# A change to a kernel

A Trainium2 kernel in raw Bass. Each change is traced through the code before it is run; then its result is given, and at the end why.

## The inputs

From the reference program:

~~~python
kernel_name = 'mk_xattn_ffn_d2_seqx_r8_77e9d5'
~~~

The reference program's inputs, by name, type and shape:

~~~text
x: float32 [4, 256, 256]
itok_BxS_13_99985: int32 [4, 256]
ctx_2048: float32 [4, 256, 256]
L0_ffn_weight: bfloat16 [256, 256]
L1_xattn_Wq: float32 [256, 256]
L1_xattn_bq: float32 [256]
L1_xattn_Wkv: float32 [256, 512]
L1_xattn_bkv: float32 [512]
L1_xattn_Wp: float32 [256, 256]
L1_xattn_bp: float32 [256]
L1_ffn_weight: float32 [256, 256]
L1_ffn_bias: float32 [256]
~~~

## The kernel

This version passes the check below. Parts that the changes do not touch are left out, as marked.

~~~python
from contextlib import ExitStack
import concourse.bass as bass
from concourse import mybir
P = 128
F32 = mybir.dt.float32
BF16 = mybir.dt.bfloat16
I16 = mybir.dt.int16
I32 = mybir.dt.int32
ALU = mybir.AluOpType
ACT = mybir.ActivationFunctionType
AX = mybir.AxisListType
EPS = 1e-5
ROUND = 1.5 * 2.0 ** 23
E4M3_MAX = 448.0
E4M3_MIN_NORMAL = 2.0 ** -6
E4M3_ROUND = 1.5 * 2.0 ** 20
LN255 = 5.541263545158426
VOCAB = 12500
PARTS = 3
def build(nc, x, tok, ctx_in, w8, wq, bq, wkv, bkv, wp, bp, wt, bt, out):
    T = x.shape[0] * x.shape[1]
    D = x.shape[2]
    NT = T // P
    NK = ctx_in.shape[0] * ctx_in.shape[1]
    KT = NK // P
    E = ctx_in.shape[0]
    C = D // P
    H = 16
    HD = D // H
    NP = H // 2
    PER = VOCAB // E
    SCALE = 1.0 / HD ** 0.5
# ... lines 33 to 37 left out
    with ExitStack() as st:
        def sb(name, shape, dt=F32):
            return st.enter_context(nc.sbuf_tensor(name, shape, dt))
        def sem(name):
            return st.enter_context(nc.semaphore(name))
        xs = sb("xs", [P, NT, D])
# ... lines 44 to 52 left out
        w8_s = sb("w8_s", [P, C, D], BF16)
        wt_s = sb("wt_s", [P, C, D])
        bkv_b = sb("bkv_b", [P, 2 * D])
        bq_b = sb("bq_b", [P, D])
        bp_b = sb("bp_b", [P, D])
        bt_b = sb("bt_b", [P, D])
        identf = sb("identf", [P, P])
        identb = sb("identb", [P, P], BF16)
        onesf = sb("onesf", [P, P])
        half = sb("half", [P, NT])
        kv = sb("kv", [P, KT, 2 * D])
        kmax = sb("kmax", [P, KT, H])
        kscale = sb("kscale", [P, KT, H])
        kinv = sb("kinv", [P, KT, H])
        kq = sb("kq", [P, KT, H, HD])
        krest = sb("krest", [P, KT, H, HD])
        ksplit = sb("ksplit", [P, KT * H, 4, HD], BF16)
        keysT = sb("keysT", [P, H, NK], BF16)
        vmax = sb("vmax", [P, D])
# ... lines 72 to 110 left out
        G = 2
        NG = NT // G
# ... lines 113 to 119 left out
        qscale = sb("qscale", [P, NT, H])
        qinv = sb("qinv", [P, NT, H])
        qint = ksplit[:, :, :, :].rearrange("p (t h) s d -> p t h (s d)", h=H)
        qT = kv[:, :, :].bitcast(BF16).rearrange("p t (j q) -> p t j q", q=P)
        nmax = sb("nmax", [P, 4])
        ebias = sb("ebias", [P, 4])
        qcur = sb("qcur", [P, H])
        prob = sb("prob", [P, 2, NK], I16)
        probT = sb("probT", [P, 2, KT, P], BF16)
        lsum = sb("lsum", [P, NT, H])
        linv = sb("linv", [P, H])
# ... lines 131 to 133 left out
        ps = st.enter_context(nc.psum_tensor("ps", [P, 8, 512], F32))
        Z = ps[:, 0:2, :].rearrange("p a (e d) -> p (a e) d", d=D)
        Y = ps[:, 2:4, :].rearrange("p a (e d) -> p (a e) d", d=D)
        TRB = [4, 5]
        KVB = [6, 7]
        NS = 3
        T_all = ps[:, 6, :].bitcast(BF16)
        PV = ps[:, 7, 0:D]
# ... lines 142 to 145 left out
        consts = sem("consts")
# ... lines 147 to 165 left out
        s_full, bias_ready, exp_done = sem("s_full"), sem("bias_ready"), sem("exp_done")
        t_full, t_used_d, t_used_a, pv_done = sem("t_full"), sem("t_used_d"), sem("t_used_a"), sem("pv_done")
        st3, rstd3, h3_ready = sem("st3"), sem("rstd3"), sem("h3_ready")
        h3T_full, h3T_ready, q_full, qraw_ready = sem("h3T_full"), sem("h3T_ready"), sem("q_full"), sem("qraw_ready")
        qinv_ready, qn_ready, qint_ready = sem("qinv_ready"), sem("qn_ready"), sem("qint_ready")
        qT_full, qT_a, qT_d, qcur_ready = sem("qT_full"), sem("qT_a"), sem("qT_d"), sem("qcur_ready")
        att_ready, attT_full, attT_ready, proj_full = sem("att_ready"), sem("attT_full"), sem("attT_ready"), sem("proj_full")
        st4, rstd4, h4_ready, h4T_full, h4T_ready = sem("st4"), sem("rstd4"), sem("h4_ready"), sem("h4T_full"), sem("h4T_ready")
        tern_full, x3b_ready, x4b_ready, x4_ready = sem("tern_full"), sem("x3b_ready"), sem("x4b_ready"), sem("x4_ready")
        max_ready, keysT2, scaled_wp = sem("max_ready"), sem("keysT2"), sem("scaled_wp")
        stored = sem("stored")
        def dve_moves(u):
            return u % 8 in (0, 2, 4, 6, 7)
        DM = sum(dve_moves(u) for u in range(H))
        AM = H - DM
        def moved(eng, t, u):
            if dve_moves(u):
                eng.wait_ge(t_used_d, t * DM + sum(dve_moves(i) for i in range(u + 1)))
            else:
                eng.wait_ge(t_used_a, t * AM + sum(not dve_moves(i) for i in range(u + 1)))
        def key_bank(j):
            return 6 if j < 4 else 4 + j % 2
        block = st.enter_context(nc.Block())
        @block.sync
        def _(sp):
            for g in range(2):
                sp.dma_start(ctx[:, 4 * g:4 * g + 4, :], ctx_v[:, 4 * g:4 * g + 4, :]).then_inc(ld_ctx[g], 16)
            sp.dma_start(wkv_s[:, :, :], wkv.rearrange("(c p) n -> p c n", p=P)).then_inc(ld_wkv, 16)
            sp.dma_start(w8_s[:, :, :], w8.rearrange("(c p) n -> p c n", p=P)).then_inc(ld_w8, 16)
            sp.dma_start(wt_s[:, :, :], wt.rearrange("(c p) n -> p c n", p=P)).then_inc(ld_wt, 16)
# ... lines 196 to 204 left out
        def _(pool):
            n = [0]
            def step(ins):
                n[0] += 1
                ins.then_inc(pool_done, 1)
                pool.wait_ge(pool_done, n[0])
            g = nc.gpsimd
            g.memset(identf[:, :], 0.0).then_inc(consts, 1)
            g.memset(identb[:, :], 0.0).then_inc(consts, 1)
            g.memset(onesf[:, :], 1.0).then_inc(consts, 1)
            g.memset(half[:, :], -0.5).then_inc(consts, 1)
            pool.wait_ge(consts, 4)
            for m in (identf, identb):
                g.affine_select(out=m[:, :], in_=m[:, :], compare_op=ALU.not_equal, fill=1.0, base=0,
                                pattern=[[-1, P]], channel_multiplier=1).then_inc(idents, 1)
            g.memset(ksplit[:, :, PARTS, :], 0.0).then_inc(consts, 1)
            g.memset(keysT[:, :, :].bitcast(F32), 0.0).then_inc(consts, 1)
            def inverse_root(mean, var, ve, rs, nm, h, signal):
                step(g.tensor_scalar(ve, var, EPS, None, ALU.add))
                step(g.tensor_tensor(rs, ve, h, ALU.pow))
                step(g.tensor_tensor(nm, mean, rs, ALU.mult))
                g.tensor_scalar(nm, nm, -1.0, None, ALU.mult).then_inc(signal, 1)
            pool.wait_ge(stats_ready, 1)
            inverse_root(mv[:, :, 0], mv[:, :, 1], vareps[:, :], rstd[:, :], nmr[:, :], half[:, :], rstd_ready)
            def keys_and_values(s):
                kk = kv[:, :, 0:D].rearrange("p r (h d) -> p r h d", d=HD)
                def wide(a):
                    return a[:, :, :].unsqueeze(3).broadcast_to([P, KT, H, HD])
                if s == 0:
                    pool.wait_ge(kinv_ready, 1)
                    g.tensor_tensor(kq[:, :, :, :], kk, wide(kinv), ALU.mult).then_inc(kn_ready, 1)
                if s == 1:
                    pool.wait_ge(kround, 1)
                    g.tensor_tensor(krest[:, :, :, :], kq[:, :, :, :], wide(kscale), ALU.mult).then_inc(kd_ready, 1)
                k3 = krest[:, :, :, :].rearrange("p r h d -> p (r h) d")
                if s == 2:
                    pool.wait_ge(khi, 1)
                    g.tensor_tensor(k3, k3, ksplit[:, :, 0, :], ALU.subtract).then_inc(krest1, 1)
                if s == 3:
                    pool.wait_ge(kmid, 1)
                    g.tensor_tensor(k3, k3, ksplit[:, :, 1, :], ALU.subtract).then_inc(krest2, 1)
                if s == 4:
                    pool.wait_ge(vinv_ready, 1)
                    g.tensor_tensor(vq[:, :, :], kv[:, :, D:2 * D],
                                    vinv[:, :].unsqueeze(1).broadcast_to([P, KT, D]), ALU.mult).then_inc(vn_ready, 1)
            for s in range(NT):
                if s < 5:
                    keys_and_values(s)
                pool.wait_ge(st2, s + 1)
                inverse_root(mv[:, s, 0:1], mv[:, s, 1:2], vareps[:, s:s + 1], rstd[:, s:s + 1],
                             nmr[:, s:s + 1], half[:, 0:1], rstd2)
            for g8 in range(NG):
                pool.wait_ge(o8_ready, g8 + 1)
                xg = xs[:, G * g8:G * g8 + G, :].rearrange("p t d -> p (t d)")
                g.tensor_tensor(xg, xg, o8[:, g8 % 2, :], ALU.add).then_inc(x2_ready, 1)
            def norms(signal_in, n_in, lo, hi, signal):
                pool.wait_ge(signal_in, n_in)
                inverse_root(mv[:, lo:hi, 0], mv[:, lo:hi, 1], vareps[:, lo:hi], rstd[:, lo:hi],
                             nmr[:, lo:hi], half[:, 0:hi - lo], signal)
            for k in range(2):
                norms(st3, k + 1, k * NT // 2, (k + 1) * NT // 2, rstd3)
            pool.wait_ge(qinv_ready, 1)
            g.tensor_tensor(qraw[:, NT // 2:, :, :], qraw[:, NT // 2:, :, :],
                            qinv[:, NT // 2:, :].unsqueeze(3).broadcast_to([P, NT // 2, H, HD]),
                            ALU.mult).then_inc(qn_ready, 1)
            def exp_bias(t, u):
                i = t * H + u
                pool.wait_ge(max_ready, i + 1)
                if i >= 4:
                    pool.wait_ge(exp_done, i - 3)
                g.tensor_scalar(ebias[:, u % 4:u % 4 + 1], nmax[:, u % 4:u % 4 + 1], qcur[:, u:u + 1],
                                LN255, ALU.mult, ALU.add).then_inc(bias_ready, 1)
            for t in range(NT):
                if t >= 1:
                    pool.wait_ge(bias_ready, t * H)
                step(g.tensor_copy(qcur[:, :], qscale[:, t, :]))
                for u in range(H):
                    exp_bias(t, u)
            pool.wait_ge(ld_b, 48)
            for t in range(NT):
                step(g.tensor_tensor(xs[:, t, :], xs[:, t, :], bp_b[:, :], ALU.add))
            pool.sem_inc(x3b_ready, 1)
            for g2 in range(NG):
                norms(st4, g2 + 1, G * g2, G * g2 + G, rstd4)
                for t in range(G * g2, G * g2 + G):
                    last = g.tensor_tensor(x4[:, t, :], xs[:, t, :], bt_b[:, :], ALU.add)
                last.then_inc(x4b_ready, 1)
        @block.scalar
        def _(act):
            a = nc.scalar
            act.dma_start(xs[:, :, :], x_v).then_inc(ld_x, 16)
            act.dma_start(tokens[:, :], tok_v).then_inc(ld_tok, 16)
            act.dma_start(bkv_b[:, :], bkv.partition_broadcast(P)).then_inc(ld_bkv, 16)
            for g in range(2):
                act.wait_ge(ctxT_full, 2 * g + 2)
                a.copy(ctxT[:, 1, 512 * g:512 * g + 512], ps[:, 2 * g + 1, :]).then_inc(ctxT_a, 1)
            act.wait_ge(rstd_ready, 1)
            for t in range(NT):
                a.activation(hs[:, t, :], xs[:, t, :], ACT.Identity, bias=nmr[:, t:t + 1],
                             scale=rstd[:, t:t + 1]).then_inc(h_ready, 1)
            def copy_hT(t):
                act.wait_ge(hT_full, t + 1)
                if t >= 2:
                    act.wait_ge(z_full, t - 1)
                a.copy(hT[:, t % 2, 0:C, :], ps[:, TRB[0], 0:D].rearrange("p (c q) -> p c q", c=C)).then_inc(hT_ready, 1)
            def copy_guT(t):
                act.wait_ge(guT_full, t + 1)
                if t >= 2:
                    act.wait_ge(y_full, t - 1)
                a.copy(guT[:, t % 2, :, :], ps[:, TRB[1], 0:D].rearrange("p (c q) -> p c q", c=C)).then_inc(guT_ready, 1)
            def second_norm(t):
                act.wait_ge(rstd2, t + 1)
                a.activation(hs[:, t, :], xs[:, t, :], ACT.Identity, bias=nmr[:, t:t + 1],
                             scale=rstd[:, t:t + 1]).then_inc(h2_ready, 1)
            def key_parts(s):
                k3 = krest[:, :, :, :].rearrange("p r h d -> p (r h) d")
                for i, (need, done) in enumerate(((kd_ready, khi), (krest1, kmid), (krest2, klo))):
                    if s == 3 + i:
                        act.wait_ge(need, 1)
                        a.copy(ksplit[:, :, i, :], k3).then_inc(done, 1)
            def copy_keys(j):
                if j == 0:
                    act.wait_ge(consts, 6)
                act.wait_ge(keysT_full, j + 1)
                a.copy(keysT[0:64, 2 * j, :], ps[0:64, key_bank(j), :].bitcast(BF16)).then_inc(keysT_ready, 1)
            copy_hT(0)
            for s in range(NT + 1):
                if s >= 1:
                    copy_guT(s - 1)
                if s + 1 < NT:
                    copy_hT(s + 1)
                if s < NT:
                    act.wait_ge(z_sel, s + 1)
                    if s >= 2:
                        act.wait_ge(gu_ready, s - 1)
                    a.activation(sig[:, s % 2, :], zsel[:, s % 2, :], ACT.Sigmoid).then_inc(sig_ready, 1)
                if s == NT:
# ... lines 342 to 350 left out
            for j in range(4, NP):
                copy_keys(j)
            act.wait_ge(hinv_ready, 1)
            def scale_ft(g):
                if g >= 2:
                    act.wait_ge(h8_ready, g - 1)
                a.activation(ft[:, g % 2, :], hs[:, G * g:G * g + G, :].rearrange("p t d -> p (t d)"), ACT.Copy,
                             scale=hinv[:, 0:1]).then_inc(ft_ready, 1)
            scale_ft(0)
            for g in range(NG):
                if g + 1 < NG:
                    scale_ft(g + 1)
                act.wait_ge(h8T_full, g + 1)
                a.copy(h8T[:, g % 2, :, :].rearrange("p c q -> p (c q)"),
                       ps[:, 6 + g % 2, :].bitcast(BF16)[:, 0:G * D]).then_inc(h8T_ready, 1)
                act.wait_ge(o8_full, g + 1)
                if g >= 2:
                    act.wait_ge(x2_ready, g - 1)
                a.activation(o8[:, g % 2, :], ps[:, g % 2, :], ACT.Copy, scale=sab[:, 0:1]).then_inc(o8_ready, 1)
            def third_norm(t):
                act.wait_ge(rstd3, 1 + t // (NT // 2))
                a.activation(hs[:, t, :], xs[:, t, :], ACT.Identity, bias=nmr[:, t:t + 1],
                             scale=rstd[:, t:t + 1]).then_inc(h3_ready, 1)
            def copy_group(g, full, dst, bank, free_after, signal):
                act.wait_ge(full, g + 1)
                if g >= 2:
                    act.wait_ge(free_after, g - 1)
                a.copy(dst[:, g % 2, :, :].rearrange("p c q -> p (c q)"), ps[:, bank, :]).then_inc(signal, 1)
            for t in range(G):
                third_norm(t)
            for g in range(NG):
                if g + 1 < NG:
                    for t in range(G * (g + 1), G * (g + 2)):
                        third_norm(t)
                copy_group(g, h3T_full, hT, g, q_full, h3T_ready)
            for t in range(0, NT, 2):
                act.wait_ge(qT_full, t + 1)
                a.copy(qT[:, t, :, :].rearrange("p j q -> p (j q)"), ps[:, t, :].bitcast(BF16)).then_inc(qT_a, 1)
            def head_exp(t, u):
                act.wait_ge(bias_ready, t * H + u + 1)
                i = t * H + u
                if i >= 2:
                    act.wait_ge(t_full, i - 1)
                a.activation(prob[:, u % 2, :], ps[:, 2 * (i % NS):2 * (i % NS) + 2, :].rearrange("p a n -> p (a n)"),
                             ACT.Exp, bias=ebias[:, u % 4:u % 4 + 1], scale=qscale[:, t, u:u + 1],
                             accum_out=lsum[:, t, u:u + 1]).then_inc(exp_done, 1)
            def head_move(t, u):
                if not dve_moves(u):
                    i = t * H + u
                    act.wait_ge(t_full, i + 1)
                    if i >= 2:
                        act.wait_ge(pv_done, i - 1)
                    a.copy(probT[:, u % 2, :, :].rearrange("p k q -> p (k q)"),
                           T_all.bitcast(I16)).then_inc(t_used_a, 1)
            for t in range(NT):
                for u in range(H):
                    head_exp(t, u)
                    if u >= 1:
                        head_move(t, u - 1)
                    elif t >= 1:
                        head_move(t - 1, H - 1)
            head_move(NT - 1, H - 1)
            def fourth_norm(t):
                act.wait_ge(rstd4, 1 + t // G)
                a.activation(hs[:, t, :], xs[:, t, :], ACT.Identity, bias=nmr[:, t:t + 1],
                             scale=rstd[:, t:t + 1]).then_inc(h4_ready, 1)
            for g in range(NG):
                copy_group(g, attT_full, attT, g, proj_full, attT_ready)
                if g >= 1:
                    for t in range(G * (g - 1), G * g):
# ... lines 421 to 428 left out
        def _(dve):
            v = nc.vector
            n = [0]
            def step(ins):
                n[0] += 1
                ins.then_inc(dve_done, 1)
                dve.wait_ge(dve_done, n[0])
# ... lines 436 to 465 left out
            def wide_wait():
                wide_uses[0] += 1
                dve.wait_ge(wide_full, wide_uses[0])
            def wide_free(ins):
                ins.then_inc(wide_used, 1)
                dve.wait_ge(wide_used, wide_uses[0])
            def fp8_round(t, e, q, signal):
                step(v.tensor_scalar(e.bitcast(I32), t.bitcast(I32), 0x7F800000, None, ALU.bitwise_and))
                step(v.tensor_scalar(e, e, E4M3_MIN_NORMAL, E4M3_ROUND, ALU.max, ALU.mult))
                step(v.tensor_tensor(t, t, e, ALU.add))
                v.tensor_tensor(q, t, e, ALU.subtract).then_inc(signal, 1)
            def background(s):
# ... lines 478 to 498 left out
                if s == 3:
                    wide_wait()
                    wide_free(v.tensor_reduce(w1[:, 0:1], ps[0:1, 7, 0:P], AX.X, ALU.max))
                    v.tensor_scalar(w1[:, 1:2], w1[:, 0:1], 1.0 / E4M3_MAX, 1e-12, ALU.mult, ALU.max).then_inc(w_ready, 1)
                if s == 4:
                    wide_wait()
# ... lines 505 to 508 left out
                if s == 5:
# ... lines 510 to 512 left out
                    dve.wait_ge(vn_ready, 1)
                    v.tensor_scalar(vals[:, :, :], vq[:, :, :], ROUND, ROUND, ALU.add, ALU.subtract).then_inc(vals_ready, 1)
                if s == 6:
                    dve.wait_ge(ld_wt, 16)
# ... lines 517 to 534 left out
            def largest_h(t):
                dve.wait_ge(h2_ready, t + 1)
                v.tensor_reduce(hmax[:, t:t + 1], hs[:, t, :], AX.X, ALU.max,
                                apply_absolute_value=True).then_inc(hmax_ready, 1)
            def add_experts(t):
                dve.wait_ge(y_full, t + 1)
                for e in range(E):
                    step(v.scalar_tensor_tensor(xs[:, t, :], Y[:, e, :], mask[:, e, t:t + 1], xs[:, t, :],
                                                ALU.mult, ALU.add))
                step(v.bn_stats(stats[:, t, :], xs[:, t, :]))
                v.bn_aggr(mv[:, t, :], stats[:, t, :]).then_inc(st2, 1)
            def copy_keys(j):
                if j == 0:
                    dve.wait_ge(consts, 6)
                dve.wait_ge(keysT_full, j + 1)
                v.tensor_copy(keysT[64:128, 2 * j + 1, :], ps[64:128, key_bank(j), :].bitcast(BF16)).then_inc(keysT2, 1)
            for s in range(NT + 1):
                if s < NT:
                    zs = zsel[:, s % 2, :]
                    dve.wait_ge(z_full, s + 1)
                    step(v.tensor_scalar(zs, Z[:, 0, :], mask[:, 0, s:s + 1], None, ALU.mult))
                    for e in range(1, E):
                        ins = v.scalar_tensor_tensor(zs, Z[:, e, :], mask[:, e, s:s + 1], zs, ALU.mult, ALU.add)
# ... lines 558 to 560 left out
                    dve.wait_ge(z_sel, s + 1)
                    v.tensor_tensor(zz[:, s % 2, :], zs, zs, ALU.mult).then_inc(dve_done, 1)
                    n[0] += 1
                    dve.wait_ge(sig_ready, s + 1)
                    dve.wait_ge(dve_done, n[0])
                    if s >= 2:
                        dve.wait_ge(guT_full, s - 1)
                    v.tensor_tensor(gu[:, s % 2, :], zz[:, s % 2, :], sig[:, s % 2, :], ALU.mult).then_inc(gu_ready, 1)
                if s >= NT - 1:
                    copy_keys(2 * (s - NT + 1))
# ... lines 571 to 582 left out
            dve.wait_ge(hmax_ready, NT)
            v.tensor_reduce(hmax1[:, :], hmax[:, :], AX.X, ALU.max).then_inc(hmax_ready, 1)
            wide_wait()
            wide_free(v.tensor_reduce(h1[:, 0:1], ps[0:1, 7, 0:P], AX.X, ALU.max))
            v.tensor_scalar(h1[:, 1:2], h1[:, 0:1], 1.0 / E4M3_MAX, 1e-12, ALU.mult, ALU.max).then_inc(hmax_ready, 1)
            wide_wait()
            wide_free(v.tensor_copy(hscale[:, :], ps[:, 7, 0:1]))
            v.tensor_tensor(sab[:, :], hscale[:, :], w8scale[:, :], ALU.mult)
            v.reciprocal(hinv[:, :], hscale[:, :]).then_inc(hinv_ready, 1)
            for g0 in range(0, NG, 2):
                pair = (g0, g0 + 1)
# ... lines 594 to 612 left out
            def q_stats(g):
                dve.wait_ge(x2_ready, g + 1)
                for t in range(G * g, G * g + G):
                    v.bn_stats(stats[:, t, :], xs[:, t, :]).then_inc(dve_done, 1)
                n[0] += G
                dve.wait_ge(dve_done, n[0])
                for t in range(G * g, G * g + G):
                    last = v.bn_aggr(mv[:, t, :], stats[:, t, :])
                return last
# ... lines 622 to 627 left out
            for g in range(NG):
                dve.wait_ge(q_full, g + 1)
                v.tensor_tensor(qraw[:, G * g:G * g + G, :, :].rearrange("p t h d -> p t (h d)"),
                                ps[:, 4 + g, :].rearrange("p (t d) -> p t d", d=D), bq_g,
                                ALU.add).then_inc(qraw_ready, 1)
            dve.wait_ge(qraw_ready, NG)
            step(v.tensor_reduce(qmax[:, :, :], qraw[:, :, :, :], AX.X, ALU.max, apply_absolute_value=True))
            step(v.tensor_scalar(qscale[:, :, :], qmax[:, :, :], SCALE / 127.0, 1e-8, ALU.mult, ALU.max))
            step(v.reciprocal(qinv[:, :, :], qscale[:, :, :]))
            v.tensor_scalar(qinv[:, :, :], qinv[:, :, :], SCALE, None, ALU.mult).then_inc(qinv_ready, 1)
            dve.wait_ge(qinv_ready, 1)
            h2 = NT // 2
# ... lines 640 to 645 left out
                for i in range(PARTS):
                    last = v.tensor_scalar(ksplit[:, half_no * h2 * H:(half_no + 1) * h2 * H, i, :],
                                           qraw[:, part, :, :].rearrange("p t h d -> p (t h) d"), ROUND, ROUND,
                                           ALU.add, ALU.subtract)
                last.then_inc(qint_ready, 1)
            for t in range(1, NT, 2):
                dve.wait_ge(qT_full, t + 1)
                v.tensor_copy(qT[:, t, :, :].rearrange("p j q -> p (j q)"), ps[:, t, :].bitcast(BF16)).then_inc(qT_d, 1)
            def head_max(t, u):
                i = t * H + u
                dve.wait_ge(s_full, i + 1)
                if i >= 4:
                    dve.wait_ge(bias_ready, i - 3)
                v.tensor_reduce(nmax[:, u % 4:u % 4 + 1],
                                     ps[:, 2 * (i % NS):2 * (i % NS) + 2, :].rearrange("p a n -> p (a n)"),
                                     AX.X, ALU.max, negate=True).then_inc(max_ready, 1)
            def head_move(t, u):
                if dve_moves(u):
                    i = t * H + u
                    dve.wait_ge(t_full, i + 1)
                    if i >= 2:
                        dve.wait_ge(pv_done, i - 1)
                    v.tensor_copy(probT[:, u % 2, :, :].rearrange("p k q -> p (k q)"),
                                  T_all.bitcast(I16)).then_inc(t_used_d, 1)
            def divide(t):
                dve.wait_ge(exp_done, (t + 1) * H)
                step(v.reciprocal(linv[:, :], lsum[:, t, :]))
                dve.wait_ge(pv_done, (t + 1) * H)
                v.tensor_tensor(att[:, t, :].rearrange("p (h d) -> p h d", d=HD),
                                PV.rearrange("p (h d) -> p h d", d=HD),
                                linv[:, :].unsqueeze(2).broadcast_to([P, H, HD]), ALU.mult).then_inc(att_ready, 1)
            for t in range(NT):
                for u in range(H):
                    head_max(t, u)
                    if u >= 2:
                        head_move(t, u - 2)
                    elif t >= 1:
                        head_move(t - 1, H - 2 + u)
                    if u == 2 and t >= 1:
                        divide(t - 1)
            head_move(NT - 1, H - 2)
            head_move(NT - 1, H - 1)
            divide(NT - 1)
            dve.wait_ge(x3b_ready, 1)
            for g in range(NG):
                dve.wait_ge(proj_full, g + 1)
                xg = xs[:, G * g:G * g + G, :].rearrange("p t d -> p (t d)")
                step(v.tensor_tensor(xg, ps[:, 4 + g, :], xg, ALU.add))
                for t in range(G * g, G * g + G):
                    v.bn_stats(stats[:, t, :], xs[:, t, :]).then_inc(dve_done, 1)
                n[0] += G
                dve.wait_ge(dve_done, n[0])
                for t in range(G * g, G * g + G):
                    last = v.bn_aggr(mv[:, t, :], stats[:, t, :])
                last.then_inc(st4, 1)
            for g in range(NG):
                dve.wait_ge(tern_full, g + 1)
                dve.wait_ge(x4b_ready, g + 1)
                xg = x4[:, G * g:G * g + G, :].rearrange("p t d -> p (t d)")
                v.tensor_tensor(xg, ps[:, 4 + g, :], xg, ALU.add).then_inc(x4_ready, 1)
        @block.tensor
        def _(pe):
# ... lines 708 to 726 left out
            def expert_hT(t):
                pe.wait_ge(h_ready, t + 1)
                if t >= 1:
                    pe.wait_ge(hT_ready, t)
                for c in range(C):
                    last = m.transpose(ps[:, TRB[0], c * P:(c + 1) * P], hs[:, t, c * P:(c + 1) * P], identf[:, :])
                last.then_inc(hT_full, 1)
            def expert_product(bank, lhs, full):
                for b in range(2):
                    for c in range(C):
                        last = m.matmul(ps[:, bank + b, :], lhs[:, c, :], ctxT[:, c, 512 * b:512 * b + 512],
                                        start=(c == 0), stop=(c == C - 1))
                last.then_inc(full, 1)
            def background(s):
# ... lines 741 to 756 left out
                if s == 3:
                    pe.wait_ge(w_ready, 2)
                    pe.wait_ge(wide_used, 3)
                    m.matmul(ps[:, 7, 0:1], onesf[0:1, :], w1[:, 1:2], start=True, stop=True).then_inc(wide_full, 1)
                if s == 4:
                    pe.wait_ge(w_ready, 3)
# ... lines 763 to 770 left out
                    pe.wait_ge(wide_used, 5)
                    for c in range(C):
                        for i in range(C):
                            last = m.transpose(ps[:, 7, i * D + c * P:i * D + (c + 1) * P],
                                               wtern[:, c, i * P:(i + 1) * P], identf[:, :])
                    last.then_inc(wide_full, 1)
            def keys_pair(j):
                if j == 0:
                    pe.wait_ge(klo, 1)
                    pe.wait_ge(consts, 6)
                elif j == 4:
                    pe.wait_ge(hT_ready, NT)
                    pe.wait_ge(guT_ready, NT)
                elif j < 4 or j >= 6:
                    done = j if j < 4 else j - 1
                    pe.wait_ge(keysT_ready, done)
                    pe.wait_ge(keysT2, done)
                for r in range(KT):
                    last = m.transpose(ps[:, key_bank(j), :].bitcast(BF16)[:, r * P:(r + 1) * P], k4[:, r, j, :], identb[:, :])
                last.then_inc(keysT_full, 1)
            k4 = ksplit[:, :, :, :].rearrange("p (r j a) s d -> p r j (a s d)", r=KT, a=2)
            def expert_gu(t):
                pe.wait_ge(gu_ready, t + 1)
                if t >= 1:
                    pe.wait_ge(guT_ready, t)
                for c in range(C):
                    last = m.transpose(ps[:, TRB[1], c * P:(c + 1) * P], gu[:, t % 2, c * P:(c + 1) * P], identf[:, :])
                last.then_inc(guT_full, 1)
# ... lines 799 to 824 left out
            pe.wait_ge(hmax_ready, NT + 2)
            m.matmul(ps[:, 7, 0:1], onesf[0:1, :], h1[:, 1:2], start=True, stop=True).then_inc(wide_full, 1)
            pe.wait_ge(wide_used, 8)
            for g in range(NG):
# ... lines 829 to 847 left out
            def turn_group(g, src, bank, need, full):
                pe.wait_ge(need, G * g + G)
                for t in range(G * g, G * g + G):
                    for c in range(C):
                        k = (t % G) * C + c
                        last = m.transpose(ps[:, bank, k * P:(k + 1) * P], src[:, t, c * P:(c + 1) * P], identf[:, :])
                last.then_inc(full, 1)
            def product_group(g, lhs, w, bank, need, full):
                pe.wait_ge(need, g + 1)
                for i in range(G):
                    for c in range(C):
                        last = m.matmul(ps[:, bank, i * D:(i + 1) * D], lhs[:, g % 2, i * C + c, :], w[:, c, :],
                                        start=(c == 0), stop=(c == C - 1))
                last.then_inc(full, 1)
# ... lines 862 to 865 left out
                    product_group(g - 1, hT, wq_s, 4 + g - 1, h3T_ready, q_full)
            pe.wait_ge(qraw_ready, NG)
            for t in range(NT):
                pe.wait_ge(qint_ready, 1 + t // (NT // 2))
                for j in range(NP):
                    last = m.transpose(ps[:, t, :].bitcast(BF16)[:, j * P:(j + 1) * P],
                                       qint[:, t, 2 * j:2 * j + 2, :].rearrange("p a x -> p (a x)"), identb[:, :])
                last.then_inc(qT_full, 1)
            def scores(t, u):
                i = t * H + u
                if i >= NS:
                    pe.wait_ge(exp_done, i - NS + 1)
                for b in range(2):
                    last = m.matmul(ps[:, 2 * (i % NS) + b, :], qT[:, t, u // 2, :], keysT[:, u, 512 * b:512 * b + 512],
                                    start=True, stop=True)
                last.then_inc(s_full, 1)
            def turn(t, u):
                i = t * H + u
                pe.wait_ge(exp_done, i + 1)
                if i >= 1:
                    moved(pe, *divmod(i - 1, H))
                for k in range(KT):
                    last = m.transpose(T_all[:, k * P:(k + 1) * P], prob[:, u % 2, k * P:(k + 1) * P].bitcast(BF16), identb[:, :])
                last.then_inc(t_full, 1)
            def weigh(t, u):
                moved(pe, t, u)
                if u == 0 and t >= 1:
                    pe.wait_ge(att_ready, t)
                for k in range(KT):
                    last = m.matmul(PV[:, u * HD:(u + 1) * HD], probT[:, u % 2, k, :], vals[:, k, u * HD:(u + 1) * HD],
                                    start=(k == 0), stop=(k == KT - 1))
                last.then_inc(pv_done, 1)
            pe.wait_ge(vals_ready, 1)
            pe.wait_ge(qT_a, NT // 2)
            pe.wait_ge(qT_d, NT // 2)
            for u in range(NS):
                scores(0, u)
            for t in range(NT):
                for u in range(H):
                    turn(t, u)
                    if u + NS < H:
                        scores(t, u + NS)
                    elif t + 1 < NT:
                        scores(t + 1, u + NS - H)
                    if u >= 1:
                        weigh(t, u - 1)
                    elif t >= 1:
                        weigh(t - 1, H - 1)
            weigh(NT - 1, H - 1)
            pe.wait_ge(scaled_wp, 1)
            for g in range(NG + 1):
                if g < NG:
                    turn_group(g, att, g, att_ready, attT_full)
                if g >= 1:
                    product_group(g - 1, attT, wp_s, 4 + g - 1, attT_ready, proj_full)
            for g in range(NG + 1):
                if g < NG:
# ... lines 923 to 928 left out
_NAMES = ["x", "itok_BxS_13_99985", "ctx_2048", "L0_ffn_weight", "L1_xattn_Wq", "L1_xattn_bq", "L1_xattn_Wkv",
          "L1_xattn_bkv", "L1_xattn_Wp", "L1_xattn_bp", "L1_ffn_weight", "L1_ffn_bias"]
def kernel(**inputs):
# ... lines 932 to 936 left out
    for name in _NAMES:
        a = np.ascontiguousarray(inputs[name])
        arrays[f"in_{name}"] = a
        args.append(nc.dram_tensor(f"in_{name}", a.shape, mybir.dt.from_np(a.dtype), kind="ExternalInput").ap())
    shape = inputs["x"].shape
    out = nc.dram_tensor("out_0", shape, mybir.dt.float32, kind="ExternalOutput").ap()
# ... lines 943 to 946 left out
~~~

## The check

Each version is built for the chip and then run in the instruction-level simulator with its race detector on. The run must end, and the outputs must be finite and agree with the reference within bounds. A version can fail by a data race, a semaphore race, a deadlock, NaN or inf, wrong values, a read of memory that it has not written, or a refusal by the build. The simulator fills memory that was never written with NaN and refuses most reads of bytes that still belong to an earlier tile.

## Change 1, to the kernel above

~~~diff
--- before.py
+++ after.py
@@ -59,6 +59,7 @@
         identf = sb("identf", [P, P])
         identb = sb("identb", [P, P], BF16)
         onesf = sb("onesf", [P, P])
+        ln255 = sb("ln255", [P, 1])
         half = sb("half", [P, NT])
         kv = sb("kv", [P, KT, 2 * D])
         kmax = sb("kmax", [P, KT, H])
@@ -172,6 +173,7 @@
         att_ready, attT_full, attT_ready, proj_full = sem("att_ready"), sem("attT_full"), sem("attT_ready"), sem("proj_full")
         st4, rstd4, h4_ready, h4T_full, h4T_ready = sem("st4"), sem("rstd4"), sem("h4_ready"), sem("h4T_full"), sem("h4T_ready")
         tern_full, x3b_ready, x4b_ready, x4_ready = sem("tern_full"), sem("x3b_ready"), sem("x4b_ready"), sem("x4_ready")
+        linv_ready, scaled_max = sem("linv_ready"), sem("scaled_max")
         max_ready, keysT2, scaled_wp = sem("max_ready"), sem("keysT2"), sem("scaled_wp")
         stored = sem("stored")
         def dve_moves(u):
@@ -183,6 +185,31 @@
                 eng.wait_ge(t_used_d, t * DM + sum(dve_moves(i) for i in range(u + 1)))
             else:
                 eng.wait_ge(t_used_a, t * AM + sum(not dve_moves(i) for i in range(u + 1)))
+        S_BUF = [u % NS for u in range(H - 1)] + [1]
+        def last_user(u):
+            d = 1
+            while S_BUF[(u - d) % H] != S_BUF[u]:
+                d += 1
+            return d
+        SCORES_AT = {}
+        for u in range(H):
+            at = u - min(last_user(u), NS)
+            SCORES_AT.setdefault(at % H, []).append((u, at < 0))
+        for heads in SCORES_AT.values():
+            heads.sort(key=lambda head: head[1])
+        def before(t, u, d=1):
+            return (t, u - d) if u >= d else (t - 1, u - d + H)
+        def count(t, u):
+            return t * H + (u + 1)
+        def first_tile(t):
+            return isinstance(t, int) and t == 0
+        def score_bank(u):
+            return ps[:, 2 * S_BUF[u]:2 * S_BUF[u] + 2, :].rearrange("p a n -> p (a n)")
+        def tiles(engine, body):
+            body(0)
+            with engine.Fori(1, NT - 1) as t:
+                body(t)
+            body(NT - 1)
         def key_bank(j):
             return 6 if j < 4 else 4 + j % 2
         block = st.enter_context(nc.Block())
@@ -213,7 +240,8 @@
             g.memset(identb[:, :], 0.0).then_inc(consts, 1)
             g.memset(onesf[:, :], 1.0).then_inc(consts, 1)
             g.memset(half[:, :], -0.5).then_inc(consts, 1)
-            pool.wait_ge(consts, 4)
+            g.memset(ln255[:, :], LN255).then_inc(consts, 1)
+            pool.wait_ge(consts, 5)
             for m in (identf, identb):
                 g.affine_select(out=m[:, :], in_=m[:, :], compare_op=ALU.not_equal, fill=1.0, base=0,
                                 pattern=[[-1, P]], channel_multiplier=1).then_inc(idents, 1)
@@ -268,22 +296,25 @@
                             qinv[:, NT // 2:, :].unsqueeze(3).broadcast_to([P, NT // 2, H, HD]),
                             ALU.mult).then_inc(qn_ready, 1)
             def exp_bias(t, u):
-                i = t * H + u
-                pool.wait_ge(max_ready, i + 1)
-                if i >= 4:
-                    pool.wait_ge(exp_done, i - 3)
-                g.tensor_scalar(ebias[:, u % 4:u % 4 + 1], nmax[:, u % 4:u % 4 + 1], qcur[:, u:u + 1],
-                                LN255, ALU.mult, ALU.add).then_inc(bias_ready, 1)
-            for t in range(NT):
-                if t >= 1:
+                pool.wait_ge(max_ready, count(t, u))
+                if not (first_tile(t) and u < 4):
+                    pool.wait_ge(exp_done, count(*before(t, u, 4)))
+                slot = slice(u % 4, u % 4 + 1)
+                g.tensor_tensor(ebias[:, slot], nmax[:, slot], qcur[:, u:u + 1], ALU.mult).then_inc(scaled_max, 1)
+                pool.wait_ge(scaled_max, count(t, u))
+                g.tensor_tensor(ebias[:, slot], ebias[:, slot], ln255[:, 0:1], ALU.add).then_inc(bias_ready, 1)
+            def attention(t):
+                if not first_tile(t):
                     pool.wait_ge(bias_ready, t * H)
-                step(g.tensor_copy(qcur[:, :], qscale[:, t, :]))
+                g.tensor_copy(qcur[:, :], qscale[:, t, :]).then_inc(qcur_ready, 1)
+                pool.wait_ge(qcur_ready, t + 1)
                 for u in range(H):
                     exp_bias(t, u)
+                    if u == H // 2:
+                        g.tensor_tensor(xs[:, t, :], xs[:, t, :], bp_b[:, :], ALU.add).then_inc(x3b_ready, 1)
             pool.wait_ge(ld_b, 48)
-            for t in range(NT):
-                step(g.tensor_tensor(xs[:, t, :], xs[:, t, :], bp_b[:, :], ALU.add))
-            pool.sem_inc(x3b_ready, 1)
+            pool.wait_ge(h3_ready, NT)
+            tiles(pool, attention)
             for g2 in range(NG):
                 norms(st4, g2 + 1, G * g2, G * g2 + G, rstd4)
                 for t in range(G * g2, G * g2 + G):
@@ -324,7 +355,7 @@
                         a.copy(ksplit[:, :, i, :], k3).then_inc(done, 1)
             def copy_keys(j):
                 if j == 0:
-                    act.wait_ge(consts, 6)
+                    act.wait_ge(consts, 7)
                 act.wait_ge(keysT_full, j + 1)
                 a.copy(keysT[0:64, 2 * j, :], ps[0:64, key_bank(j), :].bitcast(BF16)).then_inc(keysT_ready, 1)
             copy_hT(0)
@@ -387,28 +418,24 @@
                 act.wait_ge(qT_full, t + 1)
                 a.copy(qT[:, t, :, :].rearrange("p j q -> p (j q)"), ps[:, t, :].bitcast(BF16)).then_inc(qT_a, 1)
             def head_exp(t, u):
-                act.wait_ge(bias_ready, t * H + u + 1)
-                i = t * H + u
-                if i >= 2:
-                    act.wait_ge(t_full, i - 1)
-                a.activation(prob[:, u % 2, :], ps[:, 2 * (i % NS):2 * (i % NS) + 2, :].rearrange("p a n -> p (a n)"),
-                             ACT.Exp, bias=ebias[:, u % 4:u % 4 + 1], scale=qscale[:, t, u:u + 1],
-                             accum_out=lsum[:, t, u:u + 1]).then_inc(exp_done, 1)
+                act.wait_ge(bias_ready, count(t, u))
+                if not (first_tile(t) and u < 2):
+                    act.wait_ge(t_full, count(*before(t, u, 2)))
+                a.activation(prob[:, u % 2, :], score_bank(u), ACT.Exp, bias=ebias[:, u % 4:u % 4 + 1],
+                             scale=qscale[:, t, u:u + 1], accum_out=lsum[:, t, u:u + 1]).then_inc(exp_done, 1)
             def head_move(t, u):
                 if not dve_moves(u):
-                    i = t * H + u
-                    act.wait_ge(t_full, i + 1)
-                    if i >= 2:
-                        act.wait_ge(pv_done, i - 1)
+                    act.wait_ge(t_full, count(t, u))
+                    if not (first_tile(t) and u < 2):
+                        act.wait_ge(pv_done, count(*before(t, u, 2)))
                     a.copy(probT[:, u % 2, :, :].rearrange("p k q -> p (k q)"),
                            T_all.bitcast(I16)).then_inc(t_used_a, 1)
-            for t in range(NT):
+            def attention(t):
                 for u in range(H):
                     head_exp(t, u)
-                    if u >= 1:
-                        head_move(t, u - 1)
-                    elif t >= 1:
-                        head_move(t - 1, H - 1)
+                    if not (first_tile(t) and u < 1):
+                        head_move(*before(t, u))
+            tiles(act, attention)
             head_move(NT - 1, H - 1)
             def fourth_norm(t):
                 act.wait_ge(rstd4, 1 + t // G)
@@ -545,7 +572,7 @@
                 v.bn_aggr(mv[:, t, :], stats[:, t, :]).then_inc(st2, 1)
             def copy_keys(j):
                 if j == 0:
-                    dve.wait_ge(consts, 6)
+                    dve.wait_ge(consts, 7)
                 dve.wait_ge(keysT_full, j + 1)
                 v.tensor_copy(keysT[64:128, 2 * j + 1, :], ps[64:128, key_bank(j), :].bitcast(BF16)).then_inc(keysT2, 1)
             for s in range(NT + 1):
@@ -652,41 +679,38 @@
                 dve.wait_ge(qT_full, t + 1)
                 v.tensor_copy(qT[:, t, :, :].rearrange("p j q -> p (j q)"), ps[:, t, :].bitcast(BF16)).then_inc(qT_d, 1)
             def head_max(t, u):
-                i = t * H + u
-                dve.wait_ge(s_full, i + 1)
-                if i >= 4:
-                    dve.wait_ge(bias_ready, i - 3)
-                v.tensor_reduce(nmax[:, u % 4:u % 4 + 1],
-                                     ps[:, 2 * (i % NS):2 * (i % NS) + 2, :].rearrange("p a n -> p (a n)"),
-                                     AX.X, ALU.max, negate=True).then_inc(max_ready, 1)
+                dve.wait_ge(s_full, count(t, u))
+                if not (first_tile(t) and u < 4):
+                    dve.wait_ge(bias_ready, count(*before(t, u, 4)))
+                v.tensor_reduce(nmax[:, u % 4:u % 4 + 1], score_bank(u), AX.X, ALU.max,
+                                negate=True).then_inc(max_ready, 1)
             def head_move(t, u):
                 if dve_moves(u):
-                    i = t * H + u
-                    dve.wait_ge(t_full, i + 1)
-                    if i >= 2:
-                        dve.wait_ge(pv_done, i - 1)
+                    dve.wait_ge(t_full, count(t, u))
+                    if not (first_tile(t) and u < 2):
+                        dve.wait_ge(pv_done, count(*before(t, u, 2)))
                     v.tensor_copy(probT[:, u % 2, :, :].rearrange("p k q -> p (k q)"),
                                   T_all.bitcast(I16)).then_inc(t_used_d, 1)
             def divide(t):
-                dve.wait_ge(exp_done, (t + 1) * H)
-                step(v.reciprocal(linv[:, :], lsum[:, t, :]))
-                dve.wait_ge(pv_done, (t + 1) * H)
+                dve.wait_ge(exp_done, count(t, H - 1))
+                v.reciprocal(linv[:, :], lsum[:, t, :]).then_inc(linv_ready, 1)
+                dve.wait_ge(linv_ready, t + 1)
+                dve.wait_ge(pv_done, count(t, H - 1))
                 v.tensor_tensor(att[:, t, :].rearrange("p (h d) -> p h d", d=HD),
                                 PV.rearrange("p (h d) -> p h d", d=HD),
                                 linv[:, :].unsqueeze(2).broadcast_to([P, H, HD]), ALU.mult).then_inc(att_ready, 1)
-            for t in range(NT):
+            def attention(t):
                 for u in range(H):
                     head_max(t, u)
-                    if u >= 2:
-                        head_move(t, u - 2)
-                    elif t >= 1:
-                        head_move(t - 1, H - 2 + u)
-                    if u == 2 and t >= 1:
+                    if not (first_tile(t) and u < 2):
+                        head_move(*before(t, u, 2))
+                    if u == 2 and not first_tile(t):
                         divide(t - 1)
+            tiles(dve, attention)
             head_move(NT - 1, H - 2)
             head_move(NT - 1, H - 1)
             divide(NT - 1)
-            dve.wait_ge(x3b_ready, 1)
+            dve.wait_ge(x3b_ready, NT)
             for g in range(NG):
                 dve.wait_ge(proj_full, g + 1)
                 xg = xs[:, G * g:G * g + G, :].rearrange("p t d -> p (t d)")
@@ -777,7 +801,7 @@
             def keys_pair(j):
                 if j == 0:
                     pe.wait_ge(klo, 1)
-                    pe.wait_ge(consts, 6)
+                    pe.wait_ge(consts, 7)
                 elif j == 4:
                     pe.wait_ge(hT_ready, NT)
                     pe.wait_ge(guT_ready, NT)
@@ -872,45 +896,45 @@
                                        qint[:, t, 2 * j:2 * j + 2, :].rearrange("p a x -> p (a x)"), identb[:, :])
                 last.then_inc(qT_full, 1)
             def scores(t, u):
-                i = t * H + u
-                if i >= NS:
-                    pe.wait_ge(exp_done, i - NS + 1)
+                d = last_user(u)
+                if not (first_tile(t) and u < d):
+                    pe.wait_ge(exp_done, count(*before(t, u, d)))
                 for b in range(2):
-                    last = m.matmul(ps[:, 2 * (i % NS) + b, :], qT[:, t, u // 2, :], keysT[:, u, 512 * b:512 * b + 512],
+                    last = m.matmul(ps[:, 2 * S_BUF[u] + b, :], qT[:, t, u // 2, :], keysT[:, u, 512 * b:512 * b + 512],
                                     start=True, stop=True)
                 last.then_inc(s_full, 1)
             def turn(t, u):
-                i = t * H + u
-                pe.wait_ge(exp_done, i + 1)
-                if i >= 1:
-                    moved(pe, *divmod(i - 1, H))
+                pe.wait_ge(exp_done, count(t, u))
+                if not (first_tile(t) and u < 1):
+                    moved(pe, *before(t, u))
                 for k in range(KT):
                     last = m.transpose(T_all[:, k * P:(k + 1) * P], prob[:, u % 2, k * P:(k + 1) * P].bitcast(BF16), identb[:, :])
                 last.then_inc(t_full, 1)
             def weigh(t, u):
                 moved(pe, t, u)
-                if u == 0 and t >= 1:
+                if u == 0 and not first_tile(t):
                     pe.wait_ge(att_ready, t)
                 for k in range(KT):
                     last = m.matmul(PV[:, u * HD:(u + 1) * HD], probT[:, u % 2, k, :], vals[:, k, u * HD:(u + 1) * HD],
                                     start=(k == 0), stop=(k == KT - 1))
                 last.then_inc(pv_done, 1)
+            def attention(t):
+                final = isinstance(t, int) and t == NT - 1
+                for u in range(H):
+                    turn(t, u)
+                    for w, next_tile in SCORES_AT.get(u, []):
+                        if not next_tile:
+                            scores(t, w)
+                        elif not final:
+                            scores(t + 1, w)
+                    if not (first_tile(t) and u < 1):
+                        weigh(*before(t, u))
             pe.wait_ge(vals_ready, 1)
             pe.wait_ge(qT_a, NT // 2)
             pe.wait_ge(qT_d, NT // 2)
             for u in range(NS):
                 scores(0, u)
-            for t in range(NT):
-                for u in range(H):
-                    turn(t, u)
-                    if u + NS < H:
-                        scores(t, u + NS)
-                    elif t + 1 < NT:
-                        scores(t + 1, u + NS - H)
-                    if u >= 1:
-                        weigh(t, u - 1)
-                    elif t >= 1:
-                        weigh(t - 1, H - 1)
+            tiles(pe, attention)
             weigh(NT - 1, H - 1)
             pe.wait_ge(scaled_wp, 1)
             for g in range(NG + 1):
~~~

### Trace

1. The diff in order.
 - New `ln255` `[P, 1]`; new semaphores `linv_ready`, `scaled_max`.
 - Helpers `S_BUF`, `last_user`, `SCORES_AT`, `before`, `count`, `first_tile`, `score_bank`, `tiles`: they fix the score buffers (PSUM banks 0-5) and roll the tile loop.
 - Pool: fifth constant memset, `consts` 4 to 5. `exp_bias` becomes two `tensor_tensor`. `qcur` is signalled by `qcur_ready`. The `bp_b` add into `xs` moves into the tile body, behind `ld_b` and `h3_ready`.
 - ACT, DVE, PE: `consts` 6 to 7. Head functions use `count`/`before`; `divide` uses `linv_ready`; `x3b_ready` is waited to `NT`.
 - PE: `scores` waits on its buffer's last user, and `attention` follows `SCORES_AT`.

2. Sizes. `PV = ps[:, 7, 0:D]`, `G = 2` tiles per 512-column bank and transposes into `ps[:, t, :]` fit D=256, C=2, NT=8, H=16, HD=16, NS=3. `DM` = 10 and `AM` = 6.

3. Buffer map. `S_BUF` is 0,1,2 repeated for heads 0 to 14 (head 12: 0, 13: 1, 14: 2), then 1 for head 15. `last_user`: head 0 looks back over 15(1), 14(2), 13(1), 12(0), so d=4. Head 1: 0(0), 15(1), d=2. Head 2: 1, 0, 15, 14(2), d=4. Heads 3 to 14: d=3. Head 15: 14(2), 13(1), d=2.

4. `SCORES_AT`. Head 0 gets 0-3=-3, slot 13, next tile. Head 1 gets -1, slot 15, next. Head 2 gets 2-3=-1, slot 15, next. Heads 3 to 14 fall in slots 0 to 11. Head 15 falls in slot 13, same tile. The sort puts (15, False) before (0, True); slot 15 holds 1, then 2. The issue order is 3..14, 15, 0', 1', 2', so `s_full` rises in head order, as `head_max` expects. Slots 12 and 14 are empty.

5. Is a score buffer overwritten early? Head 15 of tile t writes banks 2-3 after `exp_done` reaches `count(t, 13)`. Head 0' writes banks 0-1 after head 12's exp, head 1' banks 2-3 after head 15's, and head 2' banks 4-5 after head 14's. Exp follows bias, which follows `max_ready`, so both readers are finished. On tile 0 heads 0,1,2 satisfy u<d and skip the wait; head 3 waits `exp_done` 1. The banks earlier held q transposes, whose copies are closed by `qT_a` 4 and `qT_d` 4.

6. Does the shorter look-ahead at a tile's end stall? DVE's `head_max(t, 15)` needs scores 15, issued after `turn(t, 13)`. That turn needs move 12 (12%8=4, DVE), done in DVE trip 14. `head_max(t+1, 1)` needs scores 1', after `turn(t, 15)`, which needs exp 15 and move 14 (6, DVE). DVE does move 14 in trip (t+1, 0), right after `head_max(t+1, 0)`, whose scores came in slot 13. Move 14 waits `pv_done` for head 12, weighed at PE trip 13. Exp 15 waits `t_full` for head 13, which has passed. Scores 2' waits exp 14, already needed by `turn(t, 14)`. No cycle.

7. `divide(t - 1)` in trip u=2 follows move (t,0). It needs `pv_done` through (t-1,15); PE weighs that head in trip (t,0), after DVE's move of it in trip u=1. PE's `weigh(t, 0)` then waits `att_ready` t, after `turn(t, 1)`, which needs only move (t,0). It closes without a loop.

8. Count arithmetic. `count(t,u)` equals the old i+1. For t=1, u=0, `before(1, 0, 4)` = (0, 12), count 13, the old i-3 = 13. For t=7, u=15, `before` by 2 is (7,13), count 126 = i-1. `moved(t-1, 15)` gives (t-1)*10+10. `first_tile` is false for a loop value, and every loop trip has t at least 1, so those waits are emitted correctly.

9. The trips: `body(0)`, `Fori(1, NT - 1)`, `body(NT - 1)`. With an exclusive end the loop gives 1..6 and the total is 8 tiles. The page text does not define `Fori`, and the Trainium skill does not say how register waits or register offsets are limited; nothing printed contradicts the range-like reading. Counters based on Python `n[0]` would freeze in a rolled body: the bodies contain no `step`. The old `step` uses in qcur, divide and bp are replaced by `qcur_ready` t+1, `linv_ready` t+1 and `x3b_ready`. All semaphores stay monotonic.

10. `exp_bias`. The first `tensor_tensor` writes the ebias slot after `exp_done` for head i-4, so its reader is done. The second reads it after `scaled_max` reaches i+1, then raises `bias_ready`. DVE rewrites nmax only after `bias_ready` i-3. All operands are SBUF fp32 `[P, 1]`, legal on Pool. `ln255` is memset before the `consts` 5 wait, so it is written before its first read. The arithmetic is the same product and sum.

11. `consts`: 5 memsets plus ksplit and keysT is 7, matching the three changed waits. Other waits on it, if any, are in omitted lines (PE's opening is left out); an old total of 4 or 6 is not visible there.

12. `qcur`: the copy waits `bias_ready` t*16, so all multiplications of the previous tile have finished. `qcur_ready` was declared but has no printed user in the old text, so its count starts at 0.

13. The moved xs add. Does it race with third_norm's reads of xs? `pool.wait_ge(h3_ready, NT)` requires all eight norms to be complete, and those follow `rstd3`, hence DVE's statistics. DVE's residual add waits `x3b_ready` 8, eight completions. `ld_b` 48 now comes earlier; its loads are in omitted lines, but bp_b is read only after that wait. h3 needs `rstd3`, signalled earlier on Pool, and `qn_ready` also precedes the wait, so no cycle.

14. linv: reciprocal, then wait t+1, then the multiply. The Trainium skill warns that the DRAIN after every Vector op does not make a same-engine read-after-write safe; the semaphore wait covers it. The next reciprocal comes many instructions later on DVE, after the next tile's heads; `weigh(t, 0)` waits `att_ready` t, and divide waits for pv_done of that tile, so the earlier multiply is complete.

15. Weighing. The riskiest new access is head 15's score write to banks 2-3, closed by `pe.wait_ge(exp_done, count(*before(t, u, d)))` with d=2. The remaining risk is the register-driven loop at build time. No printed line yields a failure, so the forecast is a pass.

Verdict before the run: it passes the check (chance of passing: 80 in 100).

### Result

The version passed the check.

## Why change 1 passed

A near version failed with a data race:

~~~text
PsumBankConflict: PSUM bank conflict (core 0): DVE READ(ps) and the earlier PE WRITE(ps) both use PSUM bank 2, partitions 0-31, and nothing orders them: the earlier instruction is PE instruction #577 and engine DVE is only synchronized with PE instructions through #576.
Prior Instruction I-2681 :  PE Matmult wait:S[exp_done]>=14 out=[dt.float32@ps_set+1024:[[4096, 128], [1, 512]]] in=[dt.bfloat16@keysT_set+15360:[[16384, 128], [1, 512]], dt.bfloat16@kv_set+896:[[8192, 128], [1, 128]]] start_tensor_calc=True stop_tensor_calc=True tile_size=(128, 128) tile_position=(0, 0) 
[cut]
~~~

From that version to this one:

~~~diff
--- before.py
+++ after.py
@@ -196,4 +196,6 @@
             at = u - min(last_user(u), NS)
             SCORES_AT.setdefault(at % H, []).append((u, at < 0))
+        for heads in SCORES_AT.values():
+            heads.sort(key=lambda head: head[1])
         def before(t, u, d=1):
             return (t, u - d) if u >= d else (t - 1, u - d + H)
~~~

The easiest break is PE's issue order at slot 13. Building `SCORES_AT` in head order puts head 0 of the next tile (3 below 0, so slot 13) there before head 15 of the same tile (15-2=13). `scores` signals only through `s_full`, and `head_max` waits for `count(t, u)`: the count names a head only if PE issues scores in head order. `heads.sort(key=lambda head: head[1])` puts False first, so head 15's matmuls make `s_full` 16 and the next head 0 makes it 17.

The near version lacks that sort. Its prior instruction waits `exp_done` 14, reads `keysT` at 15360 = 15·1024 and `kv` at 896 = 7·128, and writes offset 1024, bank 2: `scores(0, 15)`, b=0. The DVE read, which the message does not name, is likely `head_max(0, 15)`: its wait for 16 was met by `scores(1, 0)`, issued just before, so DVE is ordered through #576 and not #577. The rule comes from the code (a count stands for a position in issue order) and the message; the Trainium skill adds that two engines on one bank and quadrant collide. The passing run has no such conflict.

On a chip. No chip run of this version is shown, and a pass in the simulator leaves that open.

The trace in hindsight. Step 4 decided it: the sort "puts (15, False) before (0, True)", so `s_full` rises in head order.

Step 7, "which needs only move (t,0)": `turn(t, 1)` also waits `exp_done` for `count(t, 1)`.

Step 14, "divide waits for pv_done of that tile, so the earlier multiply is complete": that wait follows the reciprocal. What precedes it is `head_move` (t+1, 0), waiting `pv_done` for (t, 14); PE reaches that only after `weigh(t, 0)` waited `att_ready` t.

Steps 11 and 13 rest partly on left-out lines, step 9 on a reading of `Fori`. The result settles for the simulator that the rolled loop builds and that the `consts` totals and `ld_b` wait suffice.

To carry over. When a schedule table reorders producers that share one counting semaphore, list the issue order at each slot, above all where two tiles meet, and check that each count still names the item its consumer reads.
